# A change to a kernel

A Trainium2 kernel in raw Bass. Each change is traced through the code before it is run; then its result is given, and at the end why.

## The inputs

From the reference program:

~~~python
kernel_name = 'mk_adaln_d1_jaxref_r8_85358e'
_drawn_inputs = setup_inputs
def setup_inputs(seed: int=0):
    np.random.seed(seed)
    _w = jnp.asarray
    def _L0_attn_setup():
        import jax, jax.numpy as jnp
        import numpy as np
        B, T, D = (4, 256, 128)
        key = jax.random.key(seed)
        kx, kq, kk, kv = jax.random.split(key, 4)
        scale = 1.0 / np.sqrt(D)
        return {'x': jax.random.normal(kx, (B, T, D), dtype=jnp.float32), 'Wq': jax.random.normal(kq, (D, D), dtype=jnp.float32) * scale, 'Wk': jax.random.normal(kk, (D, D), dtype=jnp.float32) * scale, 'Wv': jax.random.normal(kv, (D, D), dtype=jnp.float32) * scale}
    _L0_attn_in = _L0_attn_setup()
    def _L0_ffn_setup():
        import jax, jax.numpy as jnp
        import numpy as np
        D = 128
        H = 256
        E = 8
        TOP_K = 2
        N_SHARED = 1
        B, S = (2, 128)
        key = jax.random.key(seed)
        ks = jax.random.split(key, 12)
        sc = 0.02
        return {'hidden': jax.random.normal(ks[0], (B, S, D), jnp.float32), 'router_w': jax.random.normal(ks[1], (D, E), jnp.float32) * sc, 'router_b': jnp.zeros((E,), jnp.float32), 'sw1': jax.random.normal(ks[2], (D, H), jnp.float32) * sc, 'sb1': jnp.zeros((H,), jnp.float32), 'sw2': jax.random.normal(ks[3], (H, D), jnp.float32) * sc, 'sb2': jnp.zeros((D,), jnp.float32), 'rw1': jax.random.normal(ks[4], (E, D, H), jnp.float32) * sc, 'rb1': jnp.zeros((E, H), jnp.float32), 'rw2': jax.random.normal(ks[5], (E, H, D), jnp.float32) * sc, 'rb2': jnp.zeros((E, D), jnp.float32)}
    _L0_ffn_in = _L0_ffn_setup()
    _L0_c = _w((lambda *s: np.random.randn(*s).astype(np.float32) * 0.05)(4, 128))
    _L0_wmod = _w((lambda *s: np.random.randn(*s).astype(np.float32) * 0.05)(128, 6 * 128) * 128 ** (-0.5))
    _d = {'L0_attn_x': _L0_attn_in['x'], 'L0_attn_Wq': _L0_attn_in['Wq'], 'L0_attn_Wk': _L0_attn_in['Wk'], 'L0_attn_Wv': _L0_attn_in['Wv'], 'L0_ffn_router_w': _L0_ffn_in['router_w'], 'L0_ffn_router_b': _L0_ffn_in['router_b'], 'L0_ffn_sw1': _L0_ffn_in['sw1'], 'L0_ffn_sb1': _L0_ffn_in['sb1'], 'L0_ffn_sw2': _L0_ffn_in['sw2'], 'L0_ffn_sb2': _L0_ffn_in['sb2'], 'L0_ffn_rw1': _L0_ffn_in['rw1'], 'L0_ffn_rb1': _L0_ffn_in['rb1'], 'L0_ffn_rw2': _L0_ffn_in['rw2'], 'L0_ffn_rb2': _L0_ffn_in['rb2'], 'L0_c': _L0_c, 'L0_wmod': _L0_wmod}
    _x0 = _d['L0_attn_x']
    _d['L0_attn_x'] = jax.random.normal(jax.random.fold_in(jax.random.key(seed), 1), (4, 512, 128), dtype=_x0.dtype)
    del _x0
    return _d
def setup_inputs(seed=0):
    import zlib
    import numpy as np
    out = dict(_drawn_inputs(seed))
    spreads = {'L0_ffn_router_b': (0.0, 0.8),
     'L0_ffn_sb1': (0.0, 0.8),
     'L0_ffn_sb2': (0.0, 0.287),
     'L0_ffn_rb1': (0.0, 0.8),
     'L0_ffn_rb2': (0.0, 0.8)}
    factors = {'L0_ffn_router_w': 8.0,
     'L0_ffn_sw1': 6.067,
     'L0_ffn_sw2': 5.556,
     'L0_ffn_rw1': 8.0,
     'L0_ffn_rw2': 8.0}
    for name, (base, spread) in spreads.items():
        noise = np.random.default_rng([zlib.crc32(name.encode()), seed]).standard_normal(out[name].shape)
        drawn = base * np.exp(spread * noise) if base else spread * noise
        out[name] = jnp.asarray(drawn.astype(out[name].dtype))
    for name, factor in factors.items():
        out[name] = (out[name] * factor).astype(out[name].dtype)
    return out
~~~

## The kernel

This version passes the check below. Parts that the changes do not touch are left out, as marked.

~~~python
import concourse.bass as bass
from concourse import mybir
from contextlib import ExitStack
import math
F32 = mybir.dt.float32
F32R = mybir.dt.float32r
ALU = mybir.AluOpType
ACT = mybir.ActivationFunctionType
AX = mybir.AxisListType
P = 128
EPS = 1e-5
def adaln_attention_moe(nc, x, early, late, router_b, w1, w2, rb2, out):
    B, S, D = x.shape
    T = S // P
    E = rb2.shape[0]
    NE = E + 1
    HC = w1.shape[2] // P
    NK = NE * HC
    assert D == P and S == 512 and w1.shape[1] == NE
    SCALE = float(D) ** -0.5
    HB = 2
# ... lines 22 to 33 stand in the diff
    H2_LO_LATE = ((B - 2, 19), (B - 1, 35))
# ... lines 35 to 41 stand in the diff
        def sem(name):
            return ctx.enter_context(nc.semaphore(name))
        def full(t):
            return t.bitcast(F32)
        early_sb = sb("early_sb", [P, early.shape[1]])
        late_sb = sb("late_sb", [P, late.shape[1]])
        c_t = early_sb[:, 0:B]
        wmod = early_sb[:, B:B + 6 * D].rearrange("p (m n) -> p m n", m=6)
        o = 0
# ... lines 51 to 57 stand in the diff
        rb2_sb = sb("rb2_sb", [KW, D])
        rb2_hi = sb("rb2_hi", [KW, D], F32R)
        rb2_st = sb("rb2_st", [KW, D], F32R)
        ident = sb("ident", [P, P])
        order = sb("order", [P, E])
        half = sb("half", [P, T])
        euler = sb("euler", [P, T, E])
        w_sb = sb("w_sb", [P, 2 * NE * HC * P])
        w1_sb = w_sb[:, 0:NE * HC * P].rearrange("p (e n) -> p e n", e=NE)
        w2_sb = w_sb[:, NE * HC * P:].rearrange("p (e n) -> p e n", e=NE)
        w1_hi = sb("w1_hi", [P, NE, HC * P], F32R)
# ... lines 69 to 99 left out
        ht = sb("ht", [P, 3, S])
        ht_hi = sb("ht_hi", [P, 2, S], F32R)
        ht_lo = sb("ht_lo", [P, 2, S], F32R)
        q_f = sb("q_f", [P, PLAIN, S])
        q_hi = sb("q_hi", [P, 2, S], F32R)
        q_lo = sb("q_lo", [P, 2, S], F32R)
        nmax = sb("nmax", [P, B, T])
        rsum = sb("rsum", [P, B, T])
        rinv = sb("rinv", [P, B, T])
        n_mid = sb("n_mid", [P, T, D])
        p_sb = sb("p_sb", [P, T, S])
        pt_sb = sb("pt_sb", [P, HB, T, HT * P])
        n2_sb = sb("n2_sb", [P, T, D])
        lg = sb("lg", [P, B, T, E])
        le = sb("le", [P, B, T, E])
        ex = sb("ex", [P, B, T, E])
        es = sb("es", [P, T])[:]
# ... lines 117 to 128 stand in the diff
        SL = 4
        act_sb = p_sb
        t_sb = pt_sb[:].rearrange("p a k q -> p (a k q)").rearrange("p (a s) -> p a s", a=SL)
        t_hi = sb("t_hi", [P, SL, S], F32R)
        t_lo = sb("t_lo", [P, SL, S], F32R)
        out_sb = x_sb[:, 0:2]
        y_sb = x_sb[:, 2:4].rearrange("p b t d -> p b (t d)")
        bank = [ctx.enter_context(nc.psum_tensor(f"bank{i}", [P, 512], F32)) for i in range(8)]
        s_ps, t_ps = bank[0:2], bank[2:4]
        a_ps, q_ps, c_ps, o_ps = bank[4:8]
        x_ps = (c_ps, o_ps)
        hid_ps = bank[0:AHEAD]
        acc_ps = bank[6:8]
        y_last_ps = (a_ps, q_ps)
        def in_q_bank(n, width, count):
# ... lines 144 to 149 stand in the diff
        chosen = (chosen_first, in_q_bank(3, E, T))
        wt = in_q_bank(4, E, T)
        er = in_q_bank(5, T, 1)[:, 0]
        lmax = in_q_bank(6, T, B)
        early_in = sem("early_in")
        x_in = [sem(f"x_in{b}") for b in range(B)]
        late_in = sem("late_in")
        small_in = sem("small_in")
        w1_in = sem("w1_in")
        w2_in = sem("w2_in")
        stored = [sem(f"stored{i}") for i in range(2)]
        stored_last = sem("stored_last")
        consts_ready = sem("consts_ready")
# ... lines 163 to 205 left out
        var_eps2_ready = sem("var_eps2_ready")
        rstd2_ready = sem("rstd2_ready")
        n2_ready = sem("n2_ready")
        n2_transposed = sem("n2_transposed")
        h2_ready = sem("h2_ready")
        h2_hi_ready = sem("h2_hi_ready")
        h2_lo_ready = sem("h2_lo_ready")
        router_mm = sem("router_mm")
        logits_ready = sem("logits_ready")
        route_steps_done = sem("route_steps_done")
        router_exp_ready = sem("router_exp_ready")
# ... lines 217 to 225 stand in the diff
        wb_in = {e: sem(f"wb_in{e}") for e in range(1, NE)}
        weighed_ready = sem("weighed_ready")
        t_hi_ready = sem("t_hi_ready")
        t_lo_ready = sem("t_lo_ready")
        accumulated = sem("accumulated")
        y_ready = sem("y_ready")
        y_transposed = sem("y_transposed")
        out_ready = sem("out_ready")
        SEQ = [(b, k) for b in range(B - 1) for k in range(NK)]
        SEQ += [(B - 1, k) for k in range(HC, NK)] + [(B - 1, k) for k in range(HC)]
        block = ctx.enter_context(nc.Block())
        HALVES = (slice(0, HT * P), slice(HT * P, S))
        def q_pieces(b):
            return tuple(zip((q_ps[:, HALVES[0]], c_ps[:, HALVES[1]]), HALVES)) if b == 0 else ((q_ps[:], slice(0, S)),)
# ... lines 240 to 242 left out
            return b + 1 + (n if b == 0 else 1)
        def weighed(K):
            return sum(k >= HC for b, k in SEQ[:K + 1])
        @block.sync
        def _(sp):
            def load_x(b):
                sp.dma_start(x_sb[:, b], x[b].rearrange("(p t) d -> p t d", t=T)).then_inc(x_in[b], 16)
            load_x(0)
            sp.dma_start(early_sb[:], early).then_inc(early_in, 16)
            sp.dma_start(late_sb[:], late).then_inc(late_in, 16)
            for b in range(1, B):
# ... lines 254 to 266 stand in the diff
                for e in range(1, NE):
                    if b:
# ... lines 269 to 275 stand in the diff
            def store_half(h):
                ts = slice(h * HT, (h + 1) * HT)
                sp.wait_ge(out_ready, B + h)
                sp.dma_start(out[B - 1].rearrange("(p t) d -> p t d", t=T)[:, ts], out_sb[:, (B - 1) % 2, ts]).then_inc(stored_last, 16)
            for b in range(B):
                spread_weights(b)
                if b:
                    store(b - 1)
            for h in range(HB):
                store_half(h)
            for i in range(2):
                sp.wait_ge(stored[i], 16 * ((B - i) // 2))
            sp.wait_ge(stored_last, 16 * HB)
# ... lines 289 to 294 stand in the diff
                i = pool.memset(order[:, e:e + 1], float(E - e))
# ... lines 296 to 302 stand in the diff
                pool.wait_ge(ves, b + 1)
                pool.tensor_tensor(rstd[:, n, b], ve[:, n, b], half[:], ALU.pow).then_inc(rss, 1)
                pool.wait_ge(rss, b + 1)
            def norm1(b):
                rsqrt_var(0, b, var_eps1_ready, rstd1_ready)
                if b < 2:
                    return
                normalise(0, b, x_sb, (), 0, n_sb[:, b], n_ready)
            def normalise(n, b, src, readers, read, dst, done):
                pool.tensor_tensor(n_mid[:], src[:, b], mv[:, n, b, :, 0:1].to_broadcast([P, T, D]), ALU.subtract).then_inc(centred, 1)
                pool.wait_ge(centred, b - 1 if n == 0 else b + B - 1)
                for reader in readers:
                    pool.wait_ge(reader, read)
                pool.tensor_tensor(dst, n_mid[:], rstd[:, n, b, :, None].to_broadcast([P, T, D]), ALU.mult).then_inc(done, 1)
# ... lines 317 to 322 left out
            def h2_split_lo(b):
                pool.wait_ge(h2_hi_ready, b + 1)
                pool.tensor_tensor(h2_lo[:, b], h2[:, b % 2], full(h2_hi[:, b]), ALU.subtract).then_inc(h2_lo_ready, 1)
            def weights_lo(e):
                pool.wait_ge(w_hi_ready, e + 1)
                pool.tensor_tensor(w1_lo[:, e], w1_sb[:, e], full(w1_hi[:, e]), ALU.subtract)
                pool.tensor_tensor(w2_lo[:, e], w2_sb[:, e], full(w2_hi[:, e]), ALU.subtract).then_inc(w_lo_ready, 1)
# ... lines 330 to 333 left out
            pool.tensor_tensor(wv_ga[:], wv[:, None].to_broadcast([P, B, D]), ga[:, :, None].to_broadcast([P, B, D]),
                               ALU.mult).then_inc(wv_ga_ready, 1)
            for u in range(U):
# ... lines 337 to 339 left out
                if u in (U - 4, U - 2):
                    norm2((u - U + 4) // HB)
                if u == U - 3:
# ... lines 343 to 353 left out
        def _(act):
            act.wait_ge(early_in, 16)
            act.activation(silu_e[:], c_t, ACT.Exp, scale=-1.0).then_inc(silu_exp_ready, 1)
            def ht_make(b):
                if b == 0:
                    act.wait_ge(cols1_ready, 1)
                    act.wait_ge(n0_half_transposed, 1)
                    act.activation(ht[:, 0, HALVES[0]], a_ps[:, HALVES[0]], ACT.Identity, scale=ca1[:, 0:1],
# ... lines 362 to 365 left out
                else:
# ... lines 367 to 370 left out
                    act.activation(ht[:, b % 3], a_ps[:], ACT.Identity, scale=ca1[:, b:b + 1], bias=cols[:, SA, b:b + 1]).then_inc(ht_ready, 1)
                if b >= PLAIN:
# ... lines 373 to 377 left out
                    act.activation(ht_hi[:, b % 2], ht[:, b % 3], ACT.Copy).then_inc(ht_hi_ready, 1)
            def q_split_hi(b):
# ... lines 380 to 383 left out
                for n, (ps, cs) in enumerate(q_pieces(b)):
                    act.wait_ge(q_ready, q_count(b, n))
                    act.activation(q_f[:, b, cs] if b < PLAIN else q_hi[:, b % 2, cs], ps, ACT.Copy).then_inc(q_hi_ready, 1)
# ... lines 387 to 393 left out
            def pt_evict(n):
# ... lines 395 to 398 left out
                act.activation(pt_sb[:, u % 2, :, i * P:(i + 1) * P], t_ps[n % 2][:].rearrange("p (k q) -> p k q", k=T),
                               ACT.Copy).then_inc(pt_ready, 1)
            def h2_make(b):
# ... lines 402 to 404 left out
                    act.wait_ge(h2_lo_ready, b - 1)
                    act.wait_ge(router_mm, b - 1)
                act.activation(h2[:, b % 2], a_ps[:], ACT.Identity, scale=cb1[:, b:b + 1], bias=cols[:, SB, b:b + 1]).then_inc(h2_ready, 1)
                act.wait_ge(h2_ready, b + 1)
                act.activation(h2_hi[:, b], h2[:, b % 2], ACT.Copy).then_inc(h2_hi_ready, 1)
            def weights_hi(e):
                if e == 0:
                    act.wait_ge(w1_in, 16)
                    act.wait_ge(w2_in, 16)
                act.activation(w1_hi[:, e], w1_sb[:, e], ACT.Copy)
                act.activation(w2_hi[:, e], w2_sb[:, e], ACT.Copy).then_inc(w_hi_ready, 1)
# ... lines 416 to 426 stand in the diff
                b, first = u // HB, u % HB == 0
                for i in range(HT):
                    if i == 0 and first and 0 < b < B - 1:
                        ht_make(b + 1)
                    if u:
                        pt_evict(HT * (u - 1) + i)
                    if i == 0 and not first and b + 1 < B:
                        q_split_hi(b + 1)
                    if i == 0 and u == U - 2:
                        router_exp(0)
                    if u == 0 and i == 1:
                        ht_make(1)
                    if u < U:
# ... lines 440 to 447 stand in the diff
                    act.wait_ge(wv_ga_transposed, 1)
                    act.activation(wvt_ga[:], o_ps[:].rearrange("p (b d) -> p b d", b=B), ACT.Copy).then_inc(wvt_ga_ready, 1)
                if 2 <= u < U - 1:
                    for e in range(NE * (u - 2) // (U - 3), NE * (u - 1) // (U - 3)):
                        weights_hi(e)
            def gelus(K):
                b, k = SEQ[K]
                act.wait_ge(hidden_ready, K + 1)
                if K >= SL:
                    if SEQ[K - SL][1] < HC:
                        act.wait_ge(t_hi_ready, K - SL + 1)
# ... lines 459 to 462 left out
            def split_hi(K):
# ... lines 464 to 468 left out
                if K >= SL:
                    act.wait_ge(accumulated, K - SL + 1)
                    act.wait_ge(t_lo_ready, K - SL + 1)
                src = act_sb if k < HC else t_sb
                act.activation(t_hi[:, K % SL], src[:, K % SL], ACT.Copy).then_inc(t_hi_ready, 1)
            def y_evac(b, cs=slice(0, S)):
                act.wait_ge(accumulated, (b + 1) * NK)
                if b >= 2:
                    act.wait_ge(y_transposed, b - 1)
                act.activation(y_sb[:, b % 2, cs], acc_ps[b % 2][:, cs], ACT.Identity, scale=gb[:, b:b + 1],
                               bias=gbb2[:, b:b + 1]).then_inc(y_ready, 1)
            for K in range(HC):
                gelus(K)
                split_hi(K)
            gelus(HC)
            for K in range(HC, B * NK):
                b, k = divmod(K, NK)
                if K + 1 < B * NK:
                    gelus(K + 1)
                for late, when in H2_LATE:
# ... lines 489 to 496 stand in the diff
                y_evac(B - 1, slice(h * HT * P, (h + 1) * HT * P))
        @block.vector
        def _(dve):
            def layer_stats(n, b, src, sts, t0, t1):
                for t in range(t0, t1):
                    i = dve.bn_stats(stats[:, n, b, t], src[:, b, t])
                i.then_inc(sts, 1)
            def layer_mean_var(n, b, sts, mvs, ves):
                dve.wait_ge(sts, (b + 1) * (1 if n == 0 else HB))
                for t in range(T):
# ... lines 507 to 509 left out
                dve.tensor_scalar(ve[:, n, b], mv[:, n, b, :, 1], EPS, None, ALU.add).then_inc(ves, 1)
# ... lines 511 to 514 left out
            def norm1(b, t0, t1):
                dve.wait_ge(rstd1_ready, b + 1)
                for t in range(t0, t1):
                    i = dve.tensor_scalar(n_sb[:, b, t], x_sb[:, b, t], mv[:, 0, b, t, 0:1], rstd[:, 0, b, t:t + 1],
                                          ALU.subtract, ALU.mult)
# ... lines 520 to 523 left out
            def ht_split_lo(b):
# ... lines 525 to 527 left out
                dve.tensor_tensor(ht_lo[:, b % 2], ht[:, b % 3], full(ht_hi[:, b % 2]), ALU.subtract).then_inc(ht_lo_ready, 1)
            def q_split_lo(b):
# ... lines 530 to 532 left out
                dve.tensor_tensor(q_lo[:, b % 2], q_ps[:], full(q_hi[:, b % 2]), ALU.subtract).then_inc(q_lo_ready, 1)
            def value_evict(b):
                dve.wait_ge(values_mm, b + 1)
                dve.tensor_copy(v_sb[:, b].rearrange("p t d -> p (t d)"), a_ps[:]).then_inc(values_ready, 1)
# ... lines 537 to 543 left out
            def residual(u):
# ... lines 545 to 547 left out
                for t in range(t0, t0 + HT):
                    i = dve.scalar_tensor_tensor(x1_sb[:, b, t], x_ps[u % 2][:, (t - t0) * D:(t - t0 + 1) * D], rinv[:, b, t:t + 1],
                                                 x_sb[:, b, t], ALU.mult, ALU.add)
# ... lines 551 to 557 left out
            def norm2(b, t):
                if t == 0:
                    dve.wait_ge(rstd2_ready, b + 1)
                    dve.wait_ge(n2_transposed, b)
                i = dve.tensor_scalar(n2_sb[:, t], x1_sb[:, b, t], mv[:, 1, b, t, 0:1], rstd[:, 1, b, t:t + 1], ALU.subtract, ALU.mult)
                if t == T - 1:
                    i.then_inc(n2_ready, 1)
            def h2_split_lo(b):
                dve.wait_ge(h2_hi_ready, b + 1)
                dve.tensor_tensor(h2_lo[:, b], h2[:, b % 2], full(h2_hi[:, b]), ALU.subtract).then_inc(h2_lo_ready, 1)
            def router_logits(b):
# ... lines 569 to 576 stand in the diff
                dve.tensor_tensor(le[:, b], lg[:, b], lmax[:, b, :, None].to_broadcast([P, T, E]), ALU.subtract).then_inc(logits_less_max_ready, 1)
            def router_steps(b):
                count = [ROUTE_STEPS * b]
                def step(make, *args):
                    if count[0]:
                        dve.wait_ge(route_steps_done, count[0])
                    make(*args).then_inc(route_steps_done, 1)
                    count[0] += 1
                def by_token(a):
                    return a[:, :, None].to_broadcast([P, T, E])
                dve.wait_ge(router_exp_ready, b + 1)
                step(dve.tensor_reduce, es, ex[:, b], AX.X, ALU.add)
                yield
                step(dve.reciprocal, er, es)
                yield
                step(dve.tensor_tensor, pr, ex[:, b], by_token(er), ALU.mult)
                yield
                for n, left in enumerate((pr, pr_left)):
                    step(dve.tensor_reduce, top, left, AX.X, ALU.max)
                    yield
                    step(dve.tensor_tensor, is_top, left, by_token(top), ALU.is_ge)
                    yield
                    step(dve.tensor_tensor, is_top, is_top, order[:, None].to_broadcast([P, T, E]), ALU.mult)
                    yield
                    step(dve.tensor_reduce, first_of, is_top, AX.X, ALU.max)
                    yield
                    step(dve.tensor_tensor, chosen[n], is_top, by_token(first_of), ALU.is_equal)
                    yield
                    if n == 0:
                        step(dve.scalar_tensor_tensor, pr_left, chosen[0], -2.0, pr, ALU.mult, ALU.add)
                        yield
                step(dve.tensor_tensor, chosen[0], chosen[0], chosen[1], ALU.add)
                yield
# ... lines 610 to 628 stand in the diff
            dve.wait_ge(silu_steps, 1)
            dve.reciprocal(silu_r[:], silu_d[:]).then_inc(silu_steps, 1)
            dve.wait_ge(silu_steps, 2)
            dve.tensor_tensor(silu_s[:], silu_r[:], c_t, ALU.mult).then_inc(silu_steps, 1)
            norm1(0, 0, HT)
            dve.wait_ge(modulation_mm, 1)
            dve.tensor_copy(cols[:, SA:GA + 1], t_ps[0][:, 0:3 * B].rearrange("p (m b) -> p m b", m=3)).then_inc(cols_ready, 1)
            dve.wait_ge(cols_ready, 1)
            dve.tensor_scalar(ca1[:], cols[:, CA], 1.0, None, ALU.add).then_inc(cols1_ready, 1)
            norm1(0, HT, T)
            dve.wait_ge(g_ready, 1)
            dve.tensor_scalar(g_f[:], q_ps[:, 0:D], SCALE, None, ALU.mult).then_inc(g_split_steps, 1)
            stats1(1)
            def gate_columns(n, m):
                dve.tensor_scalar(g_sign[:, n], cols[:, m], 0.0, 2.0, ALU.is_ge, ALU.mult).then_inc(g_cols_steps, 1)
                dve.wait_ge(g_cols_steps, 4 * n + 1)
                dve.tensor_scalar(g_unit[:, n], g_sign[:, n], -1.0, None, ALU.add).then_inc(g_cols_steps, 1)
# ... lines 646 to 650 left out
            def g_split():
# ... lines 652 to 654 left out
                dve.tensor_tensor(g_lo[:], g_f[:], full(g_hi[:]), ALU.subtract).then_inc(g_split_steps, 1)
            def set_up(u):
# ... lines 657 to 665 left out
                if u == 2:
# ... lines 667 to 669 left out
                    dve.tensor_scalar(cb1[:], cols[:, CB], 1.0, None, ALU.add).then_inc(cols1_ready, 1)
# ... lines 671 to 673 left out
                if u == 3:
# ... lines 675 to 677 left out
                    dve.tensor_copy(rb2_st[0:64], full(rb2_hi[0:64]))
                    dve.tensor_tensor(rb2_st[64:KW], rb2_sb[64:KW], full(rb2_hi[64:KW]), ALU.subtract).then_inc(rb2_steps, 1)
# ... lines 680 to 683 left out
            for u in range(U + 1):
                b, first = u // HB, u % HB == 0
                if u < U:
                    row_max(HT * u)
                    if u == U - 2:
                        route_on(ROUTE_ATTENTION[0])
                    if u == U - 1:
                        route_on(ROUTE_ATTENTION[2])
# ... lines 692 to 713 left out
                if u == U - 2:
                    route_on(ROUTE_ATTENTION[1])
                if u >= 2:
                    residual(u - 2)
                    stats2(u - 2)
                if not first and b + 3 < B:
                    stats1(b + 3)
                if u < U:
                    set_up(u)
                if u == U - 3:
                    router_logits(0)
# ... lines 725 to 731 stand in the diff
                if k < HC:
                    return
                e = k // HC
                dve.wait_ge(gelu_ready, K + 1)
                dve.wait_ge(wb_in[e], 16 * (b + 1))
                if K >= SL:
                    dve.wait_ge(t_hi_ready, K - SL + 1)
                    dve.wait_ge(t_lo_ready, K - SL + 1)
                elif K == HC:
                    dve.wait_ge(context_ready, U)
                dve.tensor_tensor(t_sb[:, K % SL], act_sb[:, K % SL], wb[b % 2][:, e - 1], ALU.mult).then_inc(weighed_ready, 1)
            def split_lo(K):
                k = SEQ[K][1]
                dve.wait_ge(t_hi_ready, K + 1)
                if K >= SL:
                    dve.wait_ge(accumulated, K - SL + 1)
                src = act_sb if k < HC else t_sb
                dve.tensor_tensor(t_lo[:, K % SL], src[:, K % SL], full(t_hi[:, K % SL]), ALU.subtract).then_inc(t_lo_ready, 1)
            def output(b):
# ... lines 751 to 753 left out
                dve.tensor_tensor(out_sb[:, b % 2].rearrange("p t d -> p (t d)"), a_ps[:],
                                  x1_sb[:, b].rearrange("p t d -> p (t d)"), ALU.add).then_inc(out_ready, 1)
            def output_half(h):
# ... lines 757 to 760 left out
                dve.tensor_tensor(out_sb[:, (B - 1) % 2, ts], y_last_ps[h][:, 0:HT * P].rearrange("p (t d) -> p t d", t=HT),
                                  x1_sb[:, B - 1, ts], ALU.add).then_inc(out_ready, 1)
            split_lo(0)
            residual(U - 1)
            split_lo(1)
            stats2(U - 1)
            for K in range(1, B * NK):
                b, k = divmod(K, NK)
                if K + 1 < B * NK:
                    weigh(K + 1)
                if b + 1 < B:
                    if b and k == ROUTE_AT[b]:
                        route = router_steps(b + 1)
                    if b == 0 or k >= ROUTE_AT[b]:
                        next(route, None)
                if K > 1:
                    split_lo(K)
                for late, when in LOGITS_LATE:
                    if K == when + 1:
                        router_logits(late)
# ... lines 781 to 788 stand in the diff
                    if K == when:
                        h2_split_lo(late)
                if b and k == 6:
                    output(b - 1)
            for h in range(HB):
                output_half(h)
        @block.tensor
        def _(pe):
            def product(ps, lhs, rhs, start=True, stop=True):
                pe.matmul(ps, lhs[0], rhs[0], start=start, stop=False)
                pe.matmul(ps, lhs[0], rhs[1], start=False, stop=False)
# ... lines 800 to 806 stand in the diff
                    pe.wait_ge(values_ready, b - 1)
                for t in range(T):
                    if b == 0 and t < T - 1:
                        pe.wait_ge(n0_tile_ready, t + 1)
                    else:
                        pe.wait_ge(n_ready, b + 1)
                    ps = o_ps if b == 0 and t >= HT else a_ps
                    i = pe.transpose(ps[:, t * P:(t + 1) * P], n_sb[:, b, t], ident[:])
                    if b == 0 and t == HT - 1:
                        i.then_inc(n0_half_transposed, 1)
                i.then_inc(n_transposed, 1)
            def q_project(b):
# ... lines 819 to 828 left out
                else:
# ... lines 830 to 836 left out
                    product(q_ps[:], (g_hi[:], g_lo[:]), (ht_hi[:, b % 2], ht_lo[:, b % 2])).then_inc(q_ready, 1)
# ... lines 838 to 852 left out
            def p_transposes(n):
# ... lines 854 to 858 left out
                for k in range(T):
                    i = pe.transpose(t_ps[n % 2][:, k * P:(k + 1) * P], p_sb[:, n % T, k * P:(k + 1) * P], ident[:])
                i.then_inc(p_transposed, 1)
            def values(b):
# ... lines 863 to 866 left out
                if b == B - 1:
                    pe.wait_ge(h2_ready, 1)
                for k in range(T):
                    i = pe.matmul(a_ps[:, k * D:(k + 1) * D], ht[:, b % 3, k * P:(k + 1) * P], wvt_ga[:, b], start=True, stop=True)
# ... lines 871 to 876 left out
                    pe.wait_ge(x1_ready, u - 1)
                elif u == 1:
                    pe.wait_ge(cols_ready, 2)
                for t in range(HT):
                    for k in range(T):
                        i = pe.matmul(x_ps[u % 2][:, t * D:(t + 1) * D], pt_sb[:, u % 2, k, t * P:(t + 1) * P], v_sb[:, b, k],
                                      start=(k == 0), stop=(k == T - 1))
                i.then_inc(context_ready, 1)
            def n2_transposes(b):
                pe.wait_ge(n2_ready, b + 1)
                pe.wait_ge(ht_ready, B)
# ... lines 888 to 895 stand in the diff
                    i = pe.transpose(a_ps[:, t * P:(t + 1) * P], n2_sb[:, t], ident[:])
                i.then_inc(n2_transposed, 1)
            def router(b):
                pe.wait_ge(h2_ready, b + 1)
                if b == 0:
                    pe.wait_ge(q_lo_ready, split_count(B - 1))
# ... lines 902 to 925 stand in the diff
            filler(4, HT * P)
            filler(1, P)
            pe.wait_ge(silu_steps, 3)
            modulation(t_ps[0], (SA, CA, GA))
            pe.wait_ge(late_in, 16)
            pe.matmul(q_ps[:, 0:D], wq, wk, start=True, stop=True).then_inc(g_ready, 1)
            n_transposes(0)
            q_project(0)
            for u in range(U + 1):
                b, first = u // HB, u % HB == 0
                for i in range(HT):
                    if i == 0 and first and 0 < b < B - 1:
                        n_transposes(b + 1)
                    if u < U:
# ... lines 940 to 946 left out
                    if i == 0 and u in (U - 3, U - 1):
                        n2_transposes((u - U + 3) // HB)
                if u == 0:
                    n_transposes(1)
                    pe.wait_ge(wv_ga_ready, 1)
                    for n in range(B):
                        i = pe.transpose(o_ps[:, n * D:(n + 1) * D], wv_ga[:, n], ident[:])
                    i.then_inc(wv_ga_transposed, 1)
                if u == 1:
                    modulation(o_ps, (SB, CB, GB))
                if u >= 2:
                    context(u - 2)
# ... lines 959 to 965 stand in the diff
                e, c = divmod(k, HC)
                if K % NK == 0:
                    pe.wait_ge(h2_hi_ready, b + 1)
                    pe.wait_ge(h2_lo_ready, b + 1)
                if b == 0 and c == 0:
                    pe.wait_ge(w_lo_ready, e + 1)
                if K < 2:
                    pe.wait_ge(probs_ready, T * B - 1 + K)
                elif K < AHEAD:
                    pe.wait_ge(pt_ready, T * B - 3 + K)
                else:
# ... lines 977 to 979 left out
            def accumulate(K):
                b, k = SEQ[K]
                e, c = divmod(k, HC)
                if K == 0:
                    pe.wait_ge(x1_ready, U - 1)
                if K == NK:
                    pe.wait_ge(x1_ready, U)
                if K % NK == 0 and b >= 2:
                    pe.wait_ge(y_ready, b - 1)
                pe.wait_ge(t_hi_ready, K + 1)
                pe.wait_ge(t_lo_ready, K + 1)
                cs = slice(c * D, (c + 1) * D)
                i = product(acc_ps[b % 2][:], (w2_hi[:, e, cs], w2_lo[:, e, cs]), (t_hi[:, K % SL], t_lo[:, K % SL]),
# ... lines 993 to 1005 stand in the diff
                    i = pe.transpose(a_ps[:, t * P:(t + 1) * P], y_sb[:, b % 2, t * P:(t + 1) * P], ident[:])
                i.then_inc(y_transposed, 1)
            def y_transposes_half(h):
                pe.wait_ge(y_ready, B + h)
                pe.wait_ge(out_ready, B - 1)
                pe.wait_ge(logits_ready, B)
                for t in range(HT):
                    n = h * HT + t
                    i = pe.transpose(y_last_ps[h][:, t * P:(t + 1) * P], y_sb[:, (B - 1) % 2, n * P:(n + 1) * P], ident[:])
                i.then_inc(y_transposed, 1)
            hidden(0)
            hidden(1)
            context(U - 1)
            hidden(2)
            hidden(3)
            for K in range(B * NK):
                b, k = divmod(K, NK)
# ... lines 1023 to 1030 stand in the diff
                for late, when in LOGITS_LATE:
# ... lines 1032 to 1038 stand in the diff
            for h in range(HB):
                y_transposes_half(h)
def kernel(L0_attn_x, L0_attn_Wq, L0_attn_Wk, L0_attn_Wv, L0_ffn_router_w, L0_ffn_router_b, L0_ffn_sw1, L0_ffn_sb1,
           L0_ffn_sw2, L0_ffn_sb2, L0_ffn_rw1, L0_ffn_rb1, L0_ffn_rw2, L0_ffn_rb2, L0_c, L0_wmod):
    import numpy as np
    import concourse.bacc as bacc
    from concourse.bass_utils import run_bass_kernel_spmd
    f = lambda a: np.asarray(a)
    E, D, H = f(L0_ffn_rw1).shape
    hc = H // P
    w1 = np.concatenate([f(L0_ffn_sw1)[None], f(L0_ffn_rw1)]).transpose(1, 0, 2)
# ... lines 1050 to 1056 stand in the diff
        "w1": w1, "w2": w2.reshape(P, E + 1, hc * D), "rb2": f(L0_ffn_rb2),
    }
    arrays = {k: np.ascontiguousarray(v) for k, v in arrays.items()}
    nc = bacc.Bacc("TRN2", target_bir_lowering=False, num_devices=1)
    args = [nc.dram_tensor(n, a.shape, mybir.dt.from_np(a.dtype), kind="ExternalInput").ap() for n, a in arrays.items()]
    out = nc.dram_tensor("out", arrays["x"].shape, F32, kind="ExternalOutput").ap()
    adaln_attention_moe(nc, *args, out)
    r = run_bass_kernel_spmd(nc, [arrays], core_ids=[0])
    return r.results[0]["out"]
~~~

## The check

Each version is built for the chip and then run in the instruction-level simulator with its race detector on. The run must end, and the outputs must be finite and agree with the reference within bounds. A version can fail by a data race, a semaphore race, a deadlock, NaN or inf, wrong values, a read of memory that it has not written, or a refusal by the build. The simulator fills memory that was never written with NaN and refuses most reads of bytes that still belong to an earlier tile.

## Change 1, to the kernel above

~~~diff
--- before.py
+++ after.py
@@ -22,12 +22,13 @@
     HT = T // HB
     U = B * HB
     KW = 64 + E
-    WHOLE = 96
+    G = 32
+    WHOLE, HI, LO = range(3)
     PLAIN = 2
     H2_LATE = ((B - 2, 0), (B - 1, 26))
     LOGITS_LATE = ((B - 2, 14), (B - 1, 31))
     VALUES_AT = {(1, 0): 0, (3, 0): 1, (HB * 2, HT - 1): 2, (U - 2, 0): 3}
-    ROUTE_ATTENTION = (6, 6, 6)
+    ROUTE_ATTENTION = (6, 6, 7)
     ROUTE_PASSAGE = (2, 4)
     WEIGHTS_LO = ((), (), (0,), (1,), (2,), (3, 4), (5, 6), ())
     NORM2_LAST = 20
@@ -35,7 +36,7 @@
     AHEAD = 4
     ROUTE_STEPS = 18
     ROUTE_AT = (0, 3, 2)
-    WT_AT = (12, 12, 11)
+    BIAS_AT = 8
     with ExitStack() as ctx:
         def sb(name, shape, dt=F32):
             return ctx.enter_context(nc.sbuf_tensor(name, shape, dt))
@@ -51,7 +52,7 @@
         wq = late_sb[:, o:o + D]; o += D
         wk = late_sb[:, o:o + D]; o += D
         wv = late_sb[:, o:o + D]; o += D
-        router_w = late_sb[:, o:o + E]; o += E
+        router_w = late_sb[:, o:o + G]; o += G
         b1 = late_sb[:, o:o + NK].rearrange("p (e c) -> p e c", c=HC); o += NK
         sb2 = late_sb[:, o:o + 1]
         rb_sb = sb("rb_sb", [P, E])
@@ -117,12 +118,13 @@
         top = sb("top", [P, T])[:]
         first_of = sb("first_of", [P, T])[:]
         chosen_first = sb("chosen_first", [P, T, E])[:]
-        wst = sb("wst", [P, T, WHOLE + E])
+        lgt = sb("lgt", [P, T, G])
+        wst = sb("wst", [P, 3, T, G])
+        wst_t = sb("wst_t", [P, 3, P])
         wt_t = sb("wt_t", [KW, 2, S], F32R)
-        wt_rows = sb("wt_rows", [WHOLE + E, 2, S])
         wb_even = sb("wb_even", [P, E, S])
         wb = (wb_even, w_sb[:, 0:E * S].rearrange("p (e s) -> p e s", e=E))
-        wt_dram = nc.dram_tensor("wt_dram", [B, E, S], F32).ap()
+        wt_dram = nc.dram_tensor("wt_dram", [B, 3, G, S], F32).ap()
         h2 = sb("h2", [P, 2, S])
         h2_hi = sb("h2_hi", [P, B, S], F32R)
         h2_lo = sb("h2_lo", [P, B, S], F32R)
@@ -144,6 +146,7 @@
             o = (B + n) * T * E
             t = q_ps[:, o:o + count * width]
             return t.rearrange("p (n w) -> p n w", n=count)
+        logits_ps = q_ps[:, 0:T * G].rearrange("p (t g) -> p t g", t=T)
         pr = in_q_bank(0, E, T)
         pr_left = in_q_bank(1, E, T)
         is_top = in_q_bank(2, E, T)
@@ -217,9 +220,10 @@
         logit_max_ready = sem("logit_max_ready")
         logits_less_max_ready = sem("logits_less_max_ready")
         wst_ready = sem("wst_ready")
-        wst_transposed = sem("wst_transposed")
-        wt_rows_ready = sem("wt_rows_ready")
-        wt_t_ready = sem("wt_t_ready")
+        logits_turned = sem("logits_turned")
+        wst_turned = sem("wst_turned")
+        wt_split_stored = sem("wt_split_stored")
+        wt_t_in = [sem(f"wt_t_in{i}") for i in range(2)]
         hidden_ready = sem("hidden_ready")
         gelu_ready = sem("gelu_ready")
         wt_stored = sem("wt_stored")
@@ -254,13 +258,24 @@
                 load_x(b)
             sp.dma_start(w1_sb, w1).then_inc(w1_in, 16)
             sp.dma_start(w2_sb, w2).then_inc(w2_in, 16)
-            sp.wait_ge(consts_ready, 5)
+            sp.wait_ge(consts_ready, 6)
             for q in (0, 32, 64):
                 sp.dma_start(rb2_sb[q:q + E, :], rb2).then_inc(small_in, 16)
             sp.dma_start(rb_sb[:], router_b.to_broadcast([P, E])).then_inc(small_in, 16)
+            def load_split(b):
+                sp.wait_ge(wt_split_stored, 32 * (b + 1))
+                if b >= 2:
+                    sp.wait_ge(accumulated, (b - 1) * NK)
+                for q, kind in ((0, HI), (32, LO), (64, HI)):
+                    sp.dma_start(full(wt_t[q:q + E, b % 2]), wt_dram[b, kind, 0:E]).then_inc(wt_t_in[b % 2], 16)
             def spread_weights(b):
-                sp.wait_ge(wt_rows_ready, b + 1)
-                sp.dma_start(wt_dram[b], wt_rows[WHOLE:WHOLE + E, b % 2]).then_inc(wt_stored, 16)
+                sp.wait_ge(wst_turned, b + 1)
+                for kind in range(3):
+                    sp.dma_start(wt_dram[b, kind].rearrange("g (t n) -> t g n", t=T),
+                                 wst_t[:, kind]).then_inc(
+                        wt_stored if kind == WHOLE else wt_split_stored, 16)
+                if b:
+                    load_split(b)
                 sp.wait_ge(wt_stored, 16 * (b + 1))
                 if b == 1:
                     sp.wait_ge(w_lo_ready, NE)
@@ -269,7 +284,9 @@
                         sp.wait_ge(wb_in[e], 16 * b)
                     if b >= 2:
                         sp.wait_ge(weighed_ready, (b - 1) * (NK - HC) - (NE - 1 - e) * HC)
-                    sp.dma_start(wb[b % 2][:, e - 1], wt_dram[b, e - 1:e].to_broadcast([P, S])).then_inc(wb_in[e], 16)
+                    sp.dma_start(wb[b % 2][:, e - 1], wt_dram[b, WHOLE, e - 1:e].to_broadcast([P, S])).then_inc(wb_in[e], 16)
+                if b == 0:
+                    load_split(b)
             def store(b):
                 sp.wait_ge(out_ready, b + 1)
                 sp.dma_start(out[b].rearrange("(p t) d -> p t d", t=T), out_sb[:, b % 2]).then_inc(stored[b % 2], 16)
@@ -289,6 +306,7 @@
         @block.gpsimd
         def _(pool):
             pool.memset(wst[:], 0.0).then_inc(filler_ready, 1)
+            pool.memset(full(wt_t[:]), 0.0).then_inc(consts_ready, 1)
             pool.memset(half[:], -0.5).then_inc(consts_ready, 1)
             pool.memset(ident[:], 0.0).then_inc(consts_ready, 1)
             for e in range(E):
@@ -296,7 +314,7 @@
             i.then_inc(consts_ready, 1)
             pool.memset(rb2_sb[:], 0.0).then_inc(consts_ready, 1)
             pool.memset(euler[:], math.e).then_inc(consts_ready, 1)
-            pool.wait_ge(consts_ready, 5)
+            pool.wait_ge(consts_ready, 6)
             pool.affine_select(out=ident[:], in_=ident[:], compare_op=ALU.not_equal, fill=1.0, base=0,
                                pattern=[[-1, P]], channel_multiplier=1).then_inc(consts_ready, 1)
             def rsqrt_var(n, b, ves, rss):
@@ -416,11 +434,6 @@
             def router_exp(b):
                 act.wait_ge(logits_less_max_ready, b + 1)
                 act.activation(ex[:, b], le[:, b], ACT.Exp).then_inc(router_exp_ready, 1)
-            def weight_rows(b):
-                act.wait_ge(wst_transposed, b + 1)
-                if b >= 2:
-                    act.wait_ge(wt_stored, 16 * (b - 1))
-                act.activation(wt_rows[WHOLE:, b % 2], a_ps[WHOLE:WHOLE + E, :], ACT.Copy).then_inc(wt_rows_ready, 1)
             ht_make(0)
             q_split_hi(0)
             for u in range(U + 1):
@@ -440,8 +453,6 @@
                         exps(HT * u + i)
                     if i == 0 and u in (U - 3, U - 1):
                         h2_make((u - U + 3) // HB)
-                if u == U - 1:
-                    weight_rows(0)
                 if u == U:
                     router_exp(1)
                 if u == 0:
@@ -489,8 +500,6 @@
                     if K == when + 2:
                         h2_make(late)
                 split_hi(K)
-                if b + 1 < B and k == WT_AT[b] + 2:
-                    weight_rows(b + 1)
                 if b and k == 2:
                     y_evac(b - 1)
             for h in range(HB):
@@ -569,8 +578,9 @@
                 dve.wait_ge(router_mm, b + 1)
                 if b == 0:
                     dve.wait_ge(small_in, 64)
-                dve.tensor_tensor(lg[:, b], q_ps[:, b * T * E:(b + 1) * T * E].rearrange("p (t e) -> p t e", t=T),
-                                  rb_sb[:, None, :].to_broadcast([P, T, E]), ALU.add).then_inc(logits_ready, 1)
+                dve.transpose(lgt[:].rearrange("p t g -> p (t g)"), q_ps[:, 0:T * G]).then_inc(logits_turned, 1)
+                dve.wait_ge(logits_turned, b + 1)
+                dve.tensor_tensor(lg[:, b], lgt[:, :, 0:E], rb_sb[:, None, :].to_broadcast([P, T, E]), ALU.add).then_inc(logits_ready, 1)
                 dve.wait_ge(logits_ready, b + 1)
                 dve.tensor_reduce(lmax[:, b], lg[:, b], AX.X, ALU.max).then_inc(logit_max_ready, 1)
                 dve.wait_ge(logit_max_ready, b + 1)
@@ -610,19 +620,20 @@
                 step(dve.tensor_tensor, wt, chosen[0], pr, ALU.mult)
                 yield
                 if b:
-                    dve.wait_ge(wst_transposed, b)
-                step(dve.tensor_copy, wst[:, :, 0:E].bitcast(F32R), wt)
+                    dve.wait_ge(wst_turned, b)
+                step(dve.tensor_copy, wst[:, HI, :, 0:E].bitcast(F32R), wt)
                 yield
-                dve.tensor_copy(wst[:, :, 64:64 + E].bitcast(F32R), wt)
-                step(dve.tensor_copy, wst[:, :, WHOLE:WHOLE + E], wt)
+                step(dve.tensor_copy, wst[:, WHOLE, :, 0:E], wt)
                 assert count[0] == ROUTE_STEPS * (b + 1)
-                dve.tensor_tensor(wst[:, :, 32:32 + E].bitcast(F32R), wt, wst[:, :, 0:E], ALU.subtract).then_inc(wst_ready, 1)
+                dve.tensor_tensor(wst[:, LO, :, 0:E].bitcast(F32R), wt, wst[:, HI, :, 0:E], ALU.subtract).then_inc(wst_ready, 1)
                 yield
-            def weights_t(b):
-                dve.wait_ge(wt_rows_ready, b + 1)
-                if b >= 2:
-                    dve.wait_ge(accumulated, (b - 1) * NK)
-                dve.tensor_copy(wt_t[:, b % 2], a_ps[0:KW, :]).then_inc(wt_t_ready, 1)
+                dve.wait_ge(route_steps_done, count[0])
+                dve.wait_ge(wst_ready, b + 1)
+                if b:
+                    dve.wait_ge(wt_stored, 16 * b)
+                    dve.wait_ge(wt_split_stored, 32 * b)
+                dve.transpose(wst_t[:].rearrange("p k n -> p (k n)"), wst[:].rearrange("p k t g -> p (k t g)")).then_inc(wst_turned, 1)
+                yield
             stats1(0)
             dve.wait_ge(silu_exp_ready, 1)
             dve.tensor_scalar(silu_d[:], silu_e[:], 1.0, None, ALU.add).then_inc(silu_steps, 1)
@@ -725,7 +736,6 @@
                 if u == U - 1:
                     router_logits(1)
                     route = router_steps(1)
-            weights_t(0)
             row_sums(U - 1)
             def weigh(K):
                 b, k = SEQ[K]
@@ -781,8 +791,6 @@
                 if b + 1 < B:
                     if b and k >= ROUTE_AT[b]:
                         next(route, None)
-                    if k == WT_AT[b] + 3:
-                        weights_t(b + 1)
                 if NORM2_LAST <= K < NORM2_LAST + T:
                     norm2(B - 1, K - NORM2_LAST)
                 for late, when in H2_LO_LATE:
@@ -800,7 +808,7 @@
                 return pe.matmul(ps, lhs[1], rhs[0], start=False, stop=stop)
             def n_transposes(b):
                 if b == 0:
-                    pe.wait_ge(consts_ready, 6)
+                    pe.wait_ge(consts_ready, 7)
                 else:
                     pe.wait_ge(ht_ready, b)
                 if b >= 2:
@@ -888,8 +896,6 @@
                 pe.wait_ge(values_ready, B - 1 if b == 0 else B)
                 if b:
                     pe.wait_ge(h2_ready, b)
-                if b >= 2:
-                    pe.wait_ge(wt_t_ready, b - 1)
                 if b == B - 1:
                     pe.wait_ge(out_ready, 1)
                 for t in range(T):
@@ -902,24 +908,14 @@
                 else:
                     pe.wait_ge(wst_ready, b)
                 for t in range(T):
-                    i = pe.matmul(q_ps[:, (b * T + t) * E:(b * T + t + 1) * E], h2[:, b % 2, t * P:(t + 1) * P], router_w, start=True, stop=True)
+                    i = pe.matmul(q_ps[t * G:(t + 1) * G, 0:T * G], router_w, h2[:, b % 2, t * P:(t + 1) * P], start=True, stop=True)
                 i.then_inc(router_mm, 1)
-            def w_transposes(b):
-                pe.wait_ge(wst_ready, b + 1)
-                pe.wait_ge(h2_ready, min(b + 2, B))
-                if b:
-                    pe.wait_ge(wt_t_ready, b)
-                if b >= 2:
-                    pe.wait_ge(out_ready, b - 1)
-                for t in range(T):
-                    i = pe.transpose(a_ps[0:WHOLE + E, t * P:(t + 1) * P], wst[:, t], ident[:])
-                i.then_inc(wst_transposed, 1)
             def modulation(ps, parts):
                 for n, m in enumerate(parts):
                     i = pe.matmul(ps[:, n * B:(n + 1) * B], wmod[:, IN_WMOD[m]], silu_s[:], start=True, stop=True)
                 i.then_inc(modulation_mm, 1)
             def filler(n, width):
-                zeros = wst[:].rearrange("p t n -> p (t n)")
+                zeros = wst[:].rearrange("p k t g -> p (k t g)")
                 for _ in range(n):
                     pe.matmul(s_ps[0][:, 0:width], zeros[:, 0:P], zeros[:, 0:width], start=True, stop=True)
             pe.wait_ge(filler_ready, 1)
@@ -959,7 +955,6 @@
                 if u == U - 3:
                     router(0)
                 if u == U - 1:
-                    w_transposes(0)
                     router(1)
             def hidden(K):
                 b, k = SEQ[K]
@@ -993,13 +988,13 @@
                             start=(K % NK == 0), stop=(K % NK == NK - 1))
                 i.then_inc(accumulated, 1)
             def expert_bias(b):
-                pe.wait_ge(wt_t_ready, b + 1)
+                pe.wait_ge(wt_t_in[b % 2], 48 * (b // 2 + 1))
                 if b == 0:
                     pe.wait_ge(rb2_steps, 2)
                 pe.matmul(acc_ps[b % 2][:], rb2_st[:], wt_t[:, b % 2], start=False, stop=False)
             def y_transposes(b):
                 pe.wait_ge(y_ready, b + 1)
-                pe.wait_ge(wt_t_ready, min(b + 2, B))
+                pe.wait_ge(h2_ready, min(b + 3, B))
                 if b:
                     pe.wait_ge(out_ready, b)
                 for t in range(T):
@@ -1023,8 +1018,6 @@
                 n = K + AHEAD
                 if n < B * NK:
                     hidden(n)
-                if b + 1 < B and k == WT_AT[b]:
-                    w_transposes(b + 1)
                 for late, when in H2_LATE:
                     if K == when:
                         n2_transposes(late)
@@ -1032,7 +1025,7 @@
                     if K == when:
                         router(late)
                 accumulate(K)
-                if k == 3:
+                if k == BIAS_AT:
                     expert_bias(b)
                 if b and k == 4:
                     y_transposes(b - 1)
@@ -1050,7 +1043,7 @@
     w2 = np.concatenate([f(L0_ffn_sw2)[None], f(L0_ffn_rw2)]).reshape(E + 1, hc, P, D).transpose(2, 0, 1, 3)
     b1 = np.concatenate([f(L0_ffn_sb1)[None], f(L0_ffn_rb1)]).reshape(E + 1, hc, P).transpose(2, 0, 1)
     early = np.concatenate([f(L0_c).T, f(L0_wmod)], axis=1)
-    late = np.concatenate([f(L0_attn_Wq), f(L0_attn_Wk), f(L0_attn_Wv), f(L0_ffn_router_w),
+    late = np.concatenate([f(L0_attn_Wq), f(L0_attn_Wk), f(L0_attn_Wv), np.pad(f(L0_ffn_router_w), ((0, 0), (0, 32 - E))),
                            b1.reshape(P, -1), f(L0_ffn_sb2)[:, None]], axis=1)
     arrays = {
         "x": f(L0_attn_x), "early": early, "late": late, "router_b": f(L0_ffn_router_b)[None],
~~~

### Trace

1. Hunks in order, with sizes B=4, S=512, T=4, E=8, NE=9, HC=2, NK=18, U=8, KW=72:
 - Constants: G=32, kinds WHOLE/HI/LO = 0/1/2, ROUTE_ATTENTION (6,6,7), WT_AT replaced by BIAS_AT=8.
 - `router_w` widened to 32 columns of `late_sb`.
 - New `lgt`, `wst` [P,3,T,G], `wst_t`; `wt_rows` gone; `wt_dram` [B,3,G,S].
 - `logits_ps` view and semaphores `logits_turned`, `wst_turned`, `wt_split_stored`, `wt_t_in[2]`.
 - SP: consts_ready 6, `load_split`, three stores per batch.
 - Pool: memset of `wt_t`.
 - ACT: `weight_rows` removed.
 - DVE: logits turned, new router tail, `weights_t` removed.
 - PE: consts_ready 7, router output at `q_ps[t*G:(t+1)*G, 0:128]`, `w_transposes` removed, changed waits in `n2_transposes`, `expert_bias` and `y_transposes`.
 - Host: padded router weight.

2. Layout of `late`: the host pads router_w to 32 columns, and `o += G` skips 32, so `b1` and `sb2` begin at the matching places. The padding is zeros.

3. Constants count. Pool increments `consts_ready` for wt_t, half, ident, the last order, rb2_sb and euler: 6. `affine_select` makes 7. SP and Pool wait for 6, PE for 7. This agrees, and the wt_t zeros are ordered before SP's loads into wt_t.

4. Router matmul. lhsT is `router_w` [128,32] and rhs is [128,128], so the output is [32,128] at partitions 0, 32, 64, 96 of one bank. Those are legal column-tile starts, and the Trainium skill (the PSUM page) says different column tiles may access one bank; `start=True` clears only the quadrants written. `in_q_bank(0)` begins at column (4+0)*32 = 128, so scratch and logits are disjoint.

5. Does batch b+1 overwrite logits still in use, now that all batches share columns 0:128? `router(b)` waits `wst_ready` b. That increment sits on the LO subtraction, issued after `router_logits(b-1)` passed `logits_turned`, and it is the last instruction of router batch b-1 that touches the q bank (it reads `wt`). The bank is therefore quiet on DVE when PE writes. For b=0 the `q_lo_ready` wait remains. Closed.

6. Token order. The DVE transposes 32×32 blocks independently, per the Trainium skill's Vector page. Input partition 32q+g, column 32c+j holds the logit of internal token 128q+32c+j. After the turn, `lgt[32q+j, c, g]` holds it. This differs from the old token placement, where partition was p and tile was t. All router steps act within one (partition, c) token, so nothing there depends on placement.
 The second turn gives `wst_t[32q+g, kind, 32c+j]`. The DRAM view "g (t n) -> t g n" puts partition 32q+g at row g, offset 128q, column 32c+j. The DRAM column is 128q+32c+j, the internal token again. The two permutations cancel.

7. The store pairs a DRAM view [4,32,128] with an SBUF source [128,128]. Is that legal? Element counts are both 16384 and walking order matches; t and g cannot be merged (steps 128 and 512). The SBUF side takes partitions from dim 0 only. The Trainium skill does not say whether unequal dim lists are accepted by the builder, so some build risk stays.

8. Router generator length. Yields: 3, then 6 for n=0, 5 for n=1, the add 15, wt 16, HI 17, WHOLE with LO 18, and the new turn 19. Steps counted: HI 17, WHOLE 18, equal to ROUTE_STEPS. Batch 0 receives 6+6+7 = 19 by u=U-1. For batch 1, the loop K=1..17 gives 17, with extras in left-out lines. Could 19 be missed? In the passing code, `weights_t(1)` at DVE K=15 needed the 18th part, with only 15 loop calls by then, so at least 3 extras exist. 17+3 = 20 covers 19. Batches 2 and 3 get two calls per K: from K=21, 19 calls end at K=30; from K=38 they end at K=47.

9. Data hazards in the tail. LO reads HI (step 17), for which WHOLE's step wait on 17 came first. The turn waits `route_steps_done` 18*(b+1) and `wst_ready` b+1, so all parts have landed. Its destination `wst_t` waits `wt_stored` 16*b and `wt_split_stored` 32*b, hence all three earlier stores finished reading. The next writing of wst waits `wst_turned` b. Columns 8..31 of each group come from the Pool memset, ordered by filler_ready through PE. No unwritten bytes are read, and no DRAM row of `wt_dram` is left unwritten in a kind that is read. `filler` uses at most 256 of the 384 wst columns.

10. Shared semaphores. HI and LO each add 16 to `wt_split_stored`; waits are only at full totals 32*(b+1), and the next batch's stores come after that wait on SP. `wt_t_in[i]` receives 48 per batch; PE waits 48 for b=0,1 and 96 for b=2,3. `load_split(2)` first waits `accumulated` 18. Matmuls complete in program order, per the Trainium skill's TensorE page, so `expert_bias(0)` at K=8 is finished before K=17 increments. That orders both the overwrite of wt_t slot 0 and the next increments. Slot 1 with `accumulated` 36 is alike.

11. Bias operands. Rows 0, 32, 64 of wt_t receive HI, LO, HI, as in the old columns of wst, matching rb2_st's hi, hi, lo. Gap rows stay zero. `full(...)` keeps the DMA from being a cast, which SP could not do; HI and LO were rounded when written through the F32R view, and block turn plus DMA preserve them. Whether the builder insists on an F32R-typed last writer is not stated.

12. Deadlock on SP. `spread_weights(0)` needs only DVE's turn at u=U-1. `expert_bias(0)` at K=8 needs `load_split(0)`, issued after eight wb loads that carry no compute wait. `load_split(1)` precedes the `w_lo_ready` wait, and is needed at K=26. `store(0)` needs output(0) near K=24, then spread(2) needs the turn at K=30 and serves K=36 on. `store(1)` needs output(1) at K=42; spread(3) needs the turn at K=47, whose own waits (48 and 96) were met by spread(2). The loads serve K=54. No cycle is found.
 `router(2)` at PE K=14 needs `wst_ready` 2: 15 loop calls plus at least 3 come before DVE's logits wait at K=15.

13. The a_ps bank after the removals. n2_transposes(2) waits h2_ready 2. y_transposes(0) at K=22 waits h2_ready 3, made around ACT K=2. n2_transposes(3) at K=26 waits out_ready 1. y_transposes(1) at K=40 waits h2_ready 4, made at ACT K=28. Each earlier reader is covered; the removed waits belonged to the removed users of a_ps.

14. Space: wt_rows freed 4 KiB per partition; wst shrank, and lgt, wst_t and late add about 2.1 KiB. The total falls.

15. The riskiest new access is the reuse of `q_ps[:, 0:128]` by all batches; `pe.wait_ge(wst_ready, b)` closes it. The token permutation cancels and the counts agree. What remains is builder acceptance of the unequal DMA views and of F32 writes into an F32R operand. The forecast is that the version passes.

Verdict before the run: it passes the check (chance of passing: 76 in 100).

### Result

The version passed the check. It also gave the right result on a Trainium2 chip.

## Why change 1 passed

A near version failed with a semaphore race:

~~~text
SemaphoreRace: SP (I-152) increments semaphore 173:wt_t_in from 144 to 160 and is not ordered after PE (I-2845)'s wait for it >= 144, which can be met by SP (I-116) (incremented it to 112), SP (I-117) (incremented it to 128), SP (I-118) (incremented it to 144) and also by SP (I-117) (incremented it to 128), SP (I-118) (incremented it to 144) and this update: on hardware the wait may pass after either.
~~~

From that version to this one:

~~~diff
--- before.py
+++ after.py
@@ -224,5 +224,5 @@
         wst_turned = sem("wst_turned")
         wt_split_stored = sem("wt_split_stored")
-        wt_t_in = sem("wt_t_in")
+        wt_t_in = [sem(f"wt_t_in{i}") for i in range(2)]
         hidden_ready = sem("hidden_ready")
         gelu_ready = sem("gelu_ready")
@@ -268,5 +268,5 @@
                     sp.wait_ge(accumulated, (b - 1) * NK)
                 for q, kind in ((0, HI), (32, LO), (64, HI)):
-                    sp.dma_start(full(wt_t[q:q + E, b % 2]), wt_dram[b, kind, 0:E]).then_inc(wt_t_in, 16)
+                    sp.dma_start(full(wt_t[q:q + E, b % 2]), wt_dram[b, kind, 0:E]).then_inc(wt_t_in[b % 2], 16)
             def spread_weights(b):
                 sp.wait_ge(wst_turned, b + 1)
@@ -989,5 +989,5 @@
                 i.then_inc(accumulated, 1)
             def expert_bias(b):
-                pe.wait_ge(wt_t_in, 48 * (b + 1))
+                pe.wait_ge(wt_t_in[b % 2], 48 * (b // 2 + 1))
                 if b == 0:
                     pe.wait_ge(rb2_steps, 2)
~~~

The place that could most easily break is the count of the loads into `wt_t`. `load_split(b)` issues three DMAs, each adding 16, so a batch is worth 48.

In the near version all batches share one `wt_t_in`, and PE waits for `48 * (b + 1)`. The wait for 144 is the one for b=2. `load_split(3)` waits for `wt_split_stored` and for `accumulated` 2·18 = 36, the end of batch 1. Neither orders it after PE's wait for 144, nor after the increments from batch 2's loads that this wait counts. So batch 3's first load may take the semaphore from 144 to 160 while that wait is pending. The message says the wait can be met by I-117, I-118 and "this update"; I-152 is likely that first load of batch 3. The Trainium skill's DMA page gives the rule: DMAs in flight on one semaphore can fill each other's count, so each in-flight slot needs its own.

Here `wt_t_in[b % 2]` separates neighbours. Batches 0 and 2 share index 0, 1 and 3 index 1. `sp.wait_ge(accumulated, (b - 1) * NK)` puts the next increments of a slot's semaphore after the older batch's last `accumulate`, which PE issues after that batch's `expert_bias` and its wait. The waits are then 48, 48, 96, 96.

The trace in hindsight. The forecast was right. Step 10 decided it: it found the slot's semaphore protected by `accumulated` 18 and 36, which is the very place where the near version raced. Step 5 closed the reuse of the logits columns. Step 8 rested partly on an inference: "at least 3 extras exist" was deduced from the older code's need at K=15, because the lines that use `ROUTE_PASSAGE` are left out. Step 12 leans on it too, and steps 12 and 13 lean on left-out lines inside `output` and `h2_make`. The result settles the doubts in steps 7 and 11: the unequal DMA views and the DMA writes into the F32R operand are accepted, and the values are right in the simulator and on the chip.

To carry over. When a change lets DMA loads into a two-slot buffer signal PE, check that the increments by the next batch's loads are ordered after the previous batch's wait or after the increments which that wait counts; one semaphore per slot, with refills ordered after the slot's last use, keeps each count unambiguous.
